# A change to a kernel

A Trainium2 kernel in raw Bass. Each change is traced through the code before it is run; then its result is given, and at the end why.

## The inputs

From the reference program:

~~~python
kernel_name = 'mk_metaformer_d2_conv_nchw256_r2_dd0124'
~~~

The reference program's inputs, by name, type and shape:

~~~text
x: float32 [4, 128, 32, 32]
L0_conv_offset_w: float32 [27, 128, 3, 3]
L0_conv_offset_b: float32 [27]
L0_conv_dcn_w: float32 [128, 128, 3, 3]
L0_ffn_attention_mask: float32 [8, 1, 1, 2048]
L0_ffn_wr: float32 [128, 1]
L0_ffn_br: float32 [1]
L0_ffn_w1: float32 [128, 512]
L0_ffn_b1: float32 [512]
L0_ffn_w2: float32 [512, 128]
L0_ffn_b2: float32 [128]
L1_conv_weight: float32 [128, 128, 3, 3]
L1_ffn_W_gat: float32 [128, 16]
L1_ffn_att_src: float32 [4, 4]
L1_ffn_att_dst: float32 [4, 4]
L1_ffn_b_gat: float32 [16]
L1_ffn_ln_gamma: float32 [16]
L1_ffn_ln_beta: float32 [16]
L1_ffn_W1: float32 [4, 128, 256]
L1_ffn_b1: float32 [4, 256]
L1_ffn_W2: float32 [4, 256, 128]
L1_ffn_b2: float32 [4, 128]
L1_ffn_edge_index: int32 [2, 524288]
~~~

## The kernel

This version passes the check below. Parts that the changes do not touch are left out, as marked.

~~~python
from collections import namedtuple
from contextlib import ExitStack
import numpy as np
import concourse.bass as bass
from concourse import mybir
F32 = mybir.dt.float32
BF16 = mybir.dt.bfloat16
I32 = mybir.dt.int32
ALU = mybir.AluOpType
ACT = mybir.ActivationFunctionType
AX_X = mybir.AxisListType.X
P = 128
IMGS = 4
SIDE = 32
POS = SIDE * SIDE
NODES = IMGS * POS
CHUNK = 512
CHUNKS = NODES // CHUNK
TILES = NODES // P
TAPS = 9
HROWS = SIDE // 2
SRC_T = POS // P
PAD = SIDE + 2
GROUP = 4
NEAR = 3
FAR = 2.9 * 2.9
RING = 3
KEPT = POS // 2 - 1
HID = 4
EDGES = 524288
ECOLS = EDGES // P
FIRST = 32
KEPT1 = ECOLS // FIRST * 8
BATCH = 96
BCHUNKS = 64
KEPT2 = BCHUNKS * 8
ROUND = 16
HALFR = ROUND // 2
KEPT_ROUNDS = 7
MAX_BATCHES = -(-ECOLS // BATCH)
MAX_ROUNDS = ECOLS * P // ROUND
LAST = NODES - 1
NONE = -8192.0
KEY_PART = 1024
SURE = 2.0 ** 27
KEY_BIAS = (-1.0, -LAST / 2, (LAST / 2 + 0.25) * SURE, (LAST - 0.5) * SURE)
BIG = 1e30
HEADS = 4
EXPERTS = 4
HE = HEADS * EXPERTS
ROW = HE + HEADS
HIS = TILES
PIECE = 16
PIECES = KEPT1 // PIECE // IMGS
LayerNorm = namedtuple("LayerNorm", "eps mean_ready centred squared var_ready std_ready inv_ready spread normed")
def metaformer_kernel(nc, a, out):
    with ExitStack() as ctx:
        def sb(name, shape, dt=F32):
            return ctx.enter_context(nc.sbuf_tensor(name, shape, dt))
        def sem(name):
            return ctx.enter_context(nc.semaphore(name))
        banks = ctx.enter_context(nc.psum_tensor("banks", [P, 8, CHUNK], F32))
        ps = [banks[:, i, :] for i in range(8)]
        bank_of = lambda i, p=slice(0, P): banks[p, bass.ds(i, 1), :].rearrange("p o c -> p (o c)")
        X = sb("X", [P, CHUNKS, CHUNK])
        T = sb("T", [P, CHUNKS, CHUNK])
        wide_buf = sb("wide_buf", [P, SRC_T * TAPS * P + 4 * GROUP * CHUNK])
        scratch = wide_buf[:, 0:SRC_T * TAPS * P]
        RW = scratch[:, 0:NODES].rearrange("p (i c) -> p i c", c=CHUNK)
        YF = scratch[:, NODES:2 * NODES].rearrange("p (i c) -> p i c", c=CHUNK)
        XP = sb("XP", [P, IMGS, PAD, PAD])
        sq = sb("sq", [P, 2, CHUNK])
        dev = sb("dev", [P, TILES])
        inv = sb("inv", [P, TILES])
        ident = sb("ident", [P, P])
        mean_w = sb("mean_w", [P, P])
        eps = sb("eps", [P, 2])
        k_bias = sb("k_bias", [P, 4])
        ones_b = sb("ones_b", [P, P], BF16)
        later = sb("later", [P, P])
        w_off = sb("w_off", [P, TAPS, 64])
        b_off = sb("b_off", [64, 1])
        taps_w = sb("taps_w", [P, 2 * TAPS * P])
        w_dcn = taps_w[:, 0:TAPS * P]
        shared = sb("shared", [P, 4096])
        split = lambda t: t.bitcast(BF16).rearrange("p (i c) -> p i c", c=CHUNK)
        OFS = split(shared[0:96, 0:2048])
        MSK = split(shared[0:96, 2048:4096])
        sel = sb("sel", [96, 2 * TAPS, P], BF16)
        zero_b = sb("zero_b", [P, CHUNK], BF16)
        neg_x = sb("neg_x", [P, 1])
        neg_y = sb("neg_y", [P, SRC_T])
        YT = scratch[:, :].rearrange("p (t k) -> p t k", t=SRC_T)
        TEN = wide_buf[:, SRC_T * TAPS * P:].rearrange("p (a b c) -> p a b c", a=4, b=GROUP)
        small = sb("small", [P, 3072])
        txm = small[:, 0:1024].rearrange("p (h c) -> p h c", h=2)
        absx = small[:, 1024:2048].rearrange("p (h c) -> p h c", h=2)
        own_img = small[:, 2048:3072]
        near_w = [TEN[:, b, :, :].rearrange("p g c -> p (g c)")[:, 0:4 * NEAR * P].rearrange("p (s c) -> p s c", c=P)
                  for b in range(RING)]
        YTN = scratch[:, 0:RING * POS].rearrange("p (r t k) -> p r t k", r=RING, t=SRC_T)
        far = sb("far", [2 * TAPS, CHUNKS])
        def near_tiles(h):
            for t in range(SRC_T):
                js = [j for j in range(4) if abs(4 * h + j - t) <= 1]
                if js:
                    yield t, js[0], len(js), NEAR * js[0] + t - (4 * h + js[0]) + 1
        def near_parts(h):
            for j in range(4):
                ts = [t for t in range(SRC_T) if abs(4 * h + j - t) <= 1]
                yield j, NEAR * j + ts[0] - (4 * h + j) + 1, len(ts)
        wr = sb("wr", [P, 1])
        wr_b = sb("wr_b", [P, P])
        br_b = sb("br_b", [P, 1])
        f_w1 = sb("f_w1", [P, HID * P])
        f_b1 = sb("f_b1", [P, HID])
        f_w2 = sb("f_w2", [P, HID, P])
        f_b2 = sb("f_b2", [P, 1])
        w_col = sb("w_col", [P, IMGS, SRC_T])
        tie = sb("tie", [P, P])
        cmp_b = TEN[:, 0:2, :, :].rearrange("p a b c -> p (a b c)").bitcast(BF16).rearrange("p (t c) -> p t c", t=SRC_T)
        hid = [TEN[:, 2 + h, :, :] for h in range(2)]
        w_conv = taps_w[:, TAPS * P:].rearrange("p (t c) -> p t c", t=TAPS)
        src_i = TEN[:, 0:2, :, :].rearrange("p a b c -> p (a b c)").bitcast(I32)
        dst_i = TEN[:, 2:4, :, :].rearrange("p a b c -> p (a b c)").bitcast(I32)
        flags = TEN[:, 0:2, :, :].rearrange("p a b c -> p (a b c)")
        code_i = TEN[:, 2:4, :, :].rearrange("p a b c -> p (a b c)").bitcast(I32)
        routed = wide_buf[:, 0:BATCH * P]
        keys = scratch[:, 0:ECOLS]
        listed = scratch[:, ECOLS:2 * ECOLS]
        generic = sb("generic", [P, MAX_BATCHES * BATCH])
        base = scratch[0:2 * TAPS, 2 * ECOLS:2 * ECOLS + POS]
        off_row, off_rem, off_sq = (generic[0:2 * TAPS, k * CHUNK:(k + 1) * CHUNK] for k in range(3))
# ... lines 134 to 138 left out
        k_key = small[:, 2 * KEY_PART:3 * KEY_PART]
        sorted_k = wide_buf[:, BATCH * P + ECOLS:BATCH * P + ECOLS + KEPT2]
        batch_k = sb("batch_k", [P, BATCH])
        kept2 = sb("kept2", [P, KEPT2])
        top8 = sb("top8", [P, 8])
        round_k = sb("round_k", [P, ROUND])
        neg_lo = sb("neg_lo", [P, 1])
        counts = sb("counts", [P, 2])
        rest_n = sb("rest_n", [P, BATCH * P // ECOLS])
        counts_max = sb("counts_max", [P, 2])
        num = sb("num", [P, 11], I32)
        N_LEFT, N_A, N_B, N_BATCH, N_EA, N_EB, N_BASE, N_ALL, N_FAR, N_KEPT, N_REST = range(11)
# ... lines 151 to 159 left out
        rounds_d = nc.dram_tensor("rounds_d", (MAX_ROUNDS, P, ROUND), F32, kind="Internal").ap()
        generic_d = nc.dram_tensor("generic_d", (P, MAX_BATCHES * BATCH), F32, kind="Internal").ap()
        table_d = nc.dram_tensor("table_d", (NODES, ROW), F32, kind="Internal").ap()
# ... lines 163 to 177 left out
        oh = [shared[:, o:o + HALFR * HIS].rearrange("p (k t) -> p k t", t=HIS) for o in (3200, 3712)]
        kept_rows = taps_w[:, 0:KEPT_ROUNDS * ROUND * ROW]
        kept_hi = sb("kept_hi", [P, KEPT_ROUNDS * ROUND])
        oh_t = shared[:, 3456:3712].rearrange("p (t k) -> p t k", t=HIS)
        sel_p = shared[:, 0:HALFR * 8 * HIS]
# ... lines 183 to 202 left out
        def image(t):
            return t[:, :, :].rearrange("p (n h) c -> p n (h c)", n=IMGS)
# ... lines 205 to 207 left out
        def layer_norm(tag, e):
            return LayerNorm(e, *(sem(f"{tag}_{n}") for n in LayerNorm._fields[1:]))
# ... lines 210 to 239 left out
        key2_in, idx2_ready, rows2_in, got2, exp2, spread2, summed2, m2_chain = (sem(n) for n in (
            "key2_in", "idx2_ready", "rows2_in", "got2", "exp2", "spread2", "summed2", "m2_chain"))
        rows1_b, rows2_b, used2, vals_ready, spread2_b, kept_chain, m3_chain, pair_chain, summed2_b = (sem(n) for n in (
            "rows1_b", "rows2_b", "used2", "vals_ready", "spread2_b", "kept_chain", "m3_chain", "pair_chain", "summed2_b"))
        f_exp, f_ask = sem("f_exp"), sem("f_ask")
        mid_ready, mid_done, my_ready, my_done = sem("mid_ready"), sem("mid_done"), sem("my_ready"), sem("my_done")
        gates_known, gates_ready, gated, gated_b, res4 = (sem(n) for n in ("gates_known", "gates_ready", "gated", "gated_b", "res4"))
        POOL_BLOCKS, DVE_BLOCKS = ((0, 1), (2, 3)), ((2, 3), (0, 1))
        def spread(engine, half, g):
            ks = slice(GROUP * g, GROUP * (g + 1))
            return engine.tensor_tensor(spread_v[g][half].rearrange("p k (t f) -> p k t f", f=ROW),
                                        oh[half][:, ks, :].unsqueeze(3).to_broadcast([P, GROUP, HIS, ROW]),
                                        vals2[:, half, ks, :].unsqueeze(2).to_broadcast([P, GROUP, HIS, ROW]), ALU.mult)
        def spread_pairs(engine, half, wait):
            spread(engine, half, 1).then_inc(pair_chain, 1)
            wait()
            t = spread_v[1][half]
            return engine.tensor_tensor(t[:, 0:GROUP // 2, :], t[:, 0:GROUP // 2, :], t[:, GROUP // 2:GROUP, :], ALU.add)
# ... lines 258 to 270 left out
        WA, WB_, WC = 16 * 7, 16 * 8, 16 * 8
        @block.sync
        def _(sp):
# ... lines 274 to 297 left out
            with sp.Fori(0, batches) as b:
                sp.wait_ge(turned, b * (BATCH // 4) + 1)
                sp.dma_start(batch_k[:, :], generic_d[:, bass.ds(b * BATCH, BATCH)]).then_inc(batch_in, 16)
                sp.wait_ge(batch_known, b + 1)
                sp.sem_inc(passed, 1)
                ea = sp.value_load(num[0:1, N_EA:N_EA + 1], min_val=1, max_val=KEPT2 // ROUND)
                eb = sp.value_load(num[0:1, N_EB:N_EB + 1], min_val=0, max_val=(BATCH * P - KEPT2) // ROUND)
                first = sp.value_load(num[0:1, N_BASE:N_BASE + 1], min_val=0, max_val=MAX_ROUNDS - BATCH * P // ROUND)
                with sp.Fori(0, ea) as r:
                    sp.wait_ge(round_ready, first + r + 1)
# ... lines 308 to 329 left out
            sp.sem_inc(key1_in, 16)
            kept_n = sp.value_load(num[0:1, N_KEPT:N_KEPT + 1], min_val=1, max_val=KEPT_ROUNDS)
            rest = sp.value_load(num[0:1, N_REST:N_REST + 1], min_val=0, max_val=MAX_ROUNDS - KEPT_ROUNDS)
            with sp.If(rest > 0):
                with sp.Fori(0, rest) as r:
# ... lines 335 to 342 left out
        def _(pool):
# ... lines 344 to 446 left out
            def gather(r, idx_ready, used, landed, by_half):
                for half in range(2):
                    pool.wait_ge(idx_ready, 2 * r + half + 2 if by_half else r + 2)
                    pool.sem_inc(passed, 1)
                    pool.wait_ge(used, 2 * r + half + 1)
                    pool.sem_inc(passed, 1)
                    for k in range(HALFR):
                        c = half * HALFR + k
                        pool.indirect_dma_start(rows_g[:, half, k, :], None, table_d,
                                                bass.IndirectOffsetOnAxis(ap=g_idx[:, c:c + 1], axis=0)).then_inc(landed[half], 16)
            with pool.Fori(0, total) as r:
                gather(r, idx1_ready, max1_done, (rows1_in, rows1_b), True)
            kept_n = pool.value_load(num[0:1, N_KEPT:N_KEPT + 1], min_val=1, max_val=KEPT_ROUNDS)
            pool.sem_inc(spread2_b, 2)
            with pool.Fori(0, kept_n) as r:
                for half in range(2):
# ... lines 463 to 465 left out
                    pool.sem_inc(passed, 1)
                    spread_pairs(nc.gpsimd, half, lambda: (pool.wait_ge(pair_chain, v + 1), pool.sem_inc(passed, 1))).then_inc(spread2_b, 1)
            rest = pool.value_load(num[0:1, N_REST:N_REST + 1], min_val=0, max_val=MAX_ROUNDS - KEPT_ROUNDS)
            with pool.If(rest > 0):
                with pool.Fori(0, rest) as r:
# ... lines 471 to 483 left out
        def _(act):
            def norm(ln, between=None):
                with act.Fori(0, IMGS) as n:
                    for h in range(2):
                        i = 2 * n + h
                        act.wait_ge(ln.centred, i + 3)
                        act.wait_ge(ln.var_ready, i + 1)
                        nc.scalar.activation(sq[:, h, :], T[:, i, :], ACT.Square).then_inc(ln.squared, 1)
                if between is not None:
                    between()
                act.wait_ge(ln.var_ready, CHUNKS + 2)
                nc.scalar.activation(dev[:, :], ps[2][:, 0:TILES], ACT.Sqrt, bias=eps[:, ln.eps:ln.eps + 1]).then_inc(ln.std_ready, 1)
# ... lines 496 to 592 left out
            with act.Fori(0, batches) as b:
                act.wait_ge(batch_ready, b + 1)
                for q in range(BATCH // 4):
                    act.wait_ge(turned, b * (BATCH // 4) + q + 2)
                    nc.scalar.activation(routed[:, q * CHUNK:(q + 1) * CHUNK], ps[4 + q % 2][:, :], ACT.Relu,
                                         bias=neg_lo[:, :]).then_inc(turned_out, 1)
# ... lines 599 to 603 left out
            def hidden(i, e):
                v = EXPERTS * i + e
                act.wait_ge(my_ready, v + 1)
                for c in range(2):
                    act.wait_ge(mid_ready, 2 * v + c + 1)
                    nc.scalar.activation(mid[:, e % 2, c, :], ps[2 + c][:, :], ACT.Gelu, bias=m_b1[:, e, c:c + 1]).then_inc(mid_done, 1)
            def expert_out(i, e):
                v = EXPERTS * i + e
                act.wait_ge(my_ready, v + 3)
                nc.scalar.activation(y_exp[e][:, i, :], ps[4 + e % 2][:, :], ACT.Identity, bias=m_b2[:, e:e + 1]).then_inc(my_done, 1)
# ... lines 614 to 633 left out
        def _(dve):
            def norm(ln, res, credit, between=(None, None)):
                dve.sem_inc(ln.centred, 2)
                with dve.Fori(0, IMGS) as n:
                    for h in range(2):
                        i = 2 * n + h
                        if res is not None:
                            dve.wait_ge(res, i + credit + 1)
                        dve.wait_ge(ln.mean_ready, i + 1)
                        nc.vector.tensor_tensor(T[:, i, :], X[:, i, :], ps[h][:, :], ALU.subtract).then_inc(ln.centred, 1)
                if between[0] is not None:
                    between[0]()
                dve.wait_ge(ln.std_ready, 1)
                nc.vector.reciprocal(inv[:, :], dev[:, :]).then_inc(ln.inv_ready, 1)
                if between[1] is not None:
                    between[1]()
                dve.sem_inc(ln.normed, 2)
                with dve.Fori(0, IMGS) as n:
                    for h in range(2):
                        i = 2 * n + h
                        dve.wait_ge(ln.spread, i + 1)
                        nc.vector.tensor_tensor(T[:, i, :], T[:, i, :], ps[6 + h][:, :], ALU.mult).then_inc(ln.normed, 1)
            def chained(s_, first=0, apart=False):
                n = [0]
                def run(ins):
                    n[0] += 1
                    ins.then_inc(s_, 1)
                    dve.wait_ge(s_, first + n[0])
                    if apart:
                        dve.sem_inc(passed, 1)
                return run, n
# ... lines 665 to 681 left out
            def first_keys():
                dve.wait_ge(edges_in, 32)
                make_keys(0)
# ... lines 685 to 729 left out
            dve.wait_ge(reduced, 1)
            run(nc.vector.tensor_scalar(num[:, N_FAR:N_FAR + 1], counts_max[:, 1:2], FAR, None, ALU.is_gt))
            run(nc.vector.tensor_scalar(num[:, N_LEFT:N_LEFT + 1], counts_max[:, 0:1], 7.0, None, ALU.add))
            run(nc.vector.tensor_scalar(num[:, N_LEFT:N_LEFT + 1], num[:, N_LEFT:N_LEFT + 1], 3, None, ALU.logical_shift_right))
# ... lines 734 to 772 left out
            run(nc.vector.tensor_tensor(num[:, N_BATCH:N_BATCH + 1], num[:, N_A:N_A + 1], num[:, N_B:N_B + 1], ALU.add))
            run(nc.vector.tensor_scalar(num[:, N_BATCH:N_BATCH + 1], num[:, N_BATCH:N_BATCH + 1], float(BATCH // 8 - 1),
                                        float((1 << 18) // (BATCH // 8) + 1), ALU.add, ALU.mult))
            run(nc.vector.tensor_scalar(num[:, N_BATCH:N_BATCH + 1], num[:, N_BATCH:N_BATCH + 1], 18, None, ALU.logical_shift_right))
            run(nc.vector.memset(num[:, N_ALL:N_ALL + 1], 0))
# ... lines 778 to 797 left out
            def weights(n, k, h):
                u = (n * TAPS + k) * 2 + h
                dve.wait_ge(rx_done, u + 1)
                dve.wait_ge(ten_done, 2 * u + 2)
                nc.vector.tensor_tensor(txm[:, h, :], absx[:, h, :], ps[3][:, :], ALU.mult).then_inc(txm_done, 1)
                dve.wait_ge(txm_done, u + 3)
                for g in range(2):
                    b, v = 2 * h + g, 2 * u + g
                    dve.wait_ge(relu_done, v + 1)
                    nc.vector.tensor_tensor(TEN[:, b, :, :], TEN[:, b, :, :],
                                            txm[:, h:h + 1, :].to_broadcast([P, GROUP, CHUNK]), ALU.mult).then_inc(ten_done, 1)
            def one_hot(n, k, h):
                u = PIECES * n + 2 * k + h
                dve.wait_ge(piece_added, u + 1)
                cols = bass.ds(u * PIECE, PIECE)
                nc.vector.tensor_tensor(oh_lo[:, h, :, :], lo_b[:, cols].unsqueeze(2).to_broadcast([P, PIECE, P]),
                                        lane_b[:, :].unsqueeze(1).to_broadcast([P, PIECE, P]), ALU.is_equal)
                nc.vector.tensor_tensor(oh_hi[:, h, :, :], hi_b[:, cols].unsqueeze(2).to_broadcast([P, PIECE, HIS]),
                                        lane_b[:, 0:HIS].unsqueeze(1).to_broadcast([P, PIECE, HIS]), ALU.is_equal).then_inc(piece_made, 1)
            def image_sums(n):
                dve.wait_ge(piece_added, PIECES * (n + 1) + 2)
                nc.vector.tensor_tensor(to_last[:, :], to_last[:, :], ps[7][:, 0:HIS], ALU.add).then_inc(shares_added, 1)
                for h in range(2):
                    i = 2 * n + h
                    nc.vector.tensor_tensor(X[:, i, :], X[:, i, :], ps[4 + h][:, :], ALU.add).then_inc(res1, 1)
# ... lines 823 to 839 left out
                            one_hot(n, k, h)
                    for k in range(PIECES // 2, TAPS):
                        for h in range(2):
                            weights(n, k, h)
                    dve.wait_ge(main_done, 4 + 4 * TAPS * (n + 1))
                    image_sums(n)
                dve.nop()
            with dve.If(is_far < 1):
                dve.sem_inc(ten_done, 2)
                dve.sem_inc(yt_done, 1)
                def keep_tap(n, k, r, h):
                    w = n * (2 * TAPS) + 2 * k + h
                    dve.wait_ge(yt_ready, w + 1)
                    nc.vector.tensor_copy(YTN[:, r, 4 * h:4 * h + 4, :], ps[6][:, :].rearrange("p (t c) -> p t c", c=P)).then_inc(yt_done, 1)
                def near_unit(n, q, s, ahead=True, coded=True):
                    u, h, k = n * (2 * TAPS) + q * (2 * RING) + s, s % 2, q * RING + s // 2
                    dve.wait_ge(rx_done, u + 1)
                    dve.wait_ge(mk_ready, u + 1)
                    dve.wait_ge(ten_done, u + 1)
                    dve.wait_ge(ten_pool, u + 1)
                    nc.vector.tensor_tensor(txm[:, h, :], absx[:, h, :], ps[3][:, :], ALU.mult).then_inc(txm_done, 1)
                    if coded:
                        one_hot(n, k, h)
                    dve.wait_ge(txm_done, u + 3)
                    dve.wait_ge(relu_done, u + 1)
                    near_mult(nc.vector, s % RING, h, DVE_BLOCKS[h]).then_inc(ten_done, 1)
                    if ahead:
                        keep_tap(n, k + 1, (s // 2 + 1) % RING, h)
                with dve.Fori(0, IMGS) as n:
                    for h in range(2):
                        keep_tap(n, 0, 0, h)
                    with dve.Fori(0, TAPS // RING - 1) as q:
                        for s in range(2 * RING):
                            near_unit(n, q, s)
                    for s in range(2 * RING):
                        at = (TAPS // RING - 1) * 2 * RING + s
                        near_unit(n, TAPS // RING - 1, s, s < 2 * RING - 2, at < PIECES)
                    dve.wait_ge(main_done, 2 * TAPS * (n + 1) + RING)
                    image_sums(n)
                dve.nop()
            dve.wait_ge(wb_in, WB_)
            nc.vector.tensor_copy(wr_b[:, :], wr[:, 0:1].to_broadcast([P, P])).then_inc(wrb_done, 1)
            norm(ln1, res1, 2)
            dve.wait_ge(wb_in, WB_)
            dve.sem_inc(rw_done, 2)
            with dve.Fori(0, IMGS) as n:
                for h in range(2):
                    i = 2 * n + h
                    dve.wait_ge(rw_ready, i + 1)
                    nc.vector.tensor_scalar(RW[:, i, :], ps[h][:, :], br_b[:, :], None, ALU.add).then_inc(rw_done, 1)
            dve.wait_ge(rw_done, 2 + CHUNKS)
            nc.vector.tensor_tensor(YF[:, :, :].rearrange("p a (b c) -> p (a b) c", c=P),
                                    RW[:, :, :].rearrange("p a (b c) -> p (a b) c", c=P),
                                    ident[:, :].unsqueeze(1).to_broadcast([P, TILES, P]), ALU.mult).then_inc(diag_done, 1)
            dve.wait_ge(diag_done, 1)
            nc.vector.tensor_reduce(w_col[:, :, :].rearrange("p n t -> p (n t)"),
                                    YF[:, :, :].rearrange("p a (b c) -> p (a b) c", c=P), AX_X, ALU.add).then_inc(col_done, 1)
            dve.wait_ge(col_done, 1)
            dve.sem_inc(rank_ready, 1)
            dve.sem_inc(kept_done, 2)
            with dve.Fori(0, IMGS) as n:
                dve.wait_ge(rank_ready, n + 1)
                rows = image(RW)
                for t in range(SRC_T):
                    own = w_col[:, n, t:t + 1]
                    e = (t + 1) * P
                    nc.vector.tensor_scalar(tie[:, :], rows[:, n, e - P:e], own, None, ALU.is_equal).then_inc(cmp_part, 1)
                    nc.vector.tensor_scalar(cmp_b[:, t, 0:e], rows[:, n, 0:e], own, None, ALU.is_lt).then_inc(cmp_part, 1)
                    if e < POS:
                        nc.vector.tensor_scalar(cmp_b[:, t, e:], rows[:, n, e:], own, None, ALU.is_le)
                    dve.wait_ge(cmp_part, (n * SRC_T + t) * 3 + 2)
                    nc.vector.tensor_tensor(tie[:, :], tie[:, :], later[:, :], ALU.mult).then_inc(cmp_part, 1)
                    dve.wait_ge(cmp_part, (n * SRC_T + t) * 3 + 3)
                    nc.vector.tensor_tensor(cmp_b[:, t, e - P:e], cmp_b[:, t, e - P:e], tie[:, :], ALU.add).then_inc(cmp_done, 1)
                    dve.wait_ge(cmp_done, n * SRC_T + t + 1)
                dve.wait_ge(rank_ready, n + 2)
                for h in range(2):
                    nc.vector.scalar_tensor_tensor(RW[:, 2 * n + h, :], ps[2 + h][:, :], float(KEPT), RW[:, 2 * n + h, :],
                                                   ALU.is_lt, ALU.mult).then_inc(kept_done, 1)
                for h in range(2):
                    i = 2 * n + h
                    dve.wait_ge(yf_done, i + 3)
                    dve.wait_ge(kept_done, i + 3)
                    nc.vector.tensor_tensor(YF[:, i, :], YF[:, i, :], RW[:, i, :], ALU.mult).then_inc(fin_a, 1)
                for h in range(2):
                    i = 2 * n + h
                    dve.wait_ge(fin_a, i + 1)
                    dve.wait_ge(fin_b, i + 1)
                    nc.vector.tensor_tensor(X[:, i, :], X[:, i, :], YF[:, i, :], ALU.add).then_inc(res2, 1)
            norm(ln2, res2, 0)
            BATCH_STEPS = 22
            dve.sem_inc(round_stored, 16)
            with dve.Fori(0, batches) as b:
                run, n = chained(b_chain, b * BATCH_STEPS, True)
                dve.sem_inc(batch_ready, 1)
                for c in range(BATCH // 16):
                    dve.wait_ge(turned_out, b * (BATCH // 4) + 4 * (c + 1) + 2)
                    dve.sem_inc(passed, 1)
                    part = routed[:, c * 4 * CHUNK:(c + 1) * 4 * CHUNK]
                    last = nc.vector.scalar_tensor_tensor(part, part, float(1 << 17), part, ALU.is_le, ALU.mult)
                run(last)
                parts = routed.rearrange("p (s c) -> p c s", c=BCHUNKS)
                for c in range(BCHUNKS):
                    last = nc.vector.max(kept2[:, 8 * c:8 * c + 8], parts[:, c, :])
                run(last)
                fl = wide_buf[:, BATCH * P:BATCH * P + ECOLS]
                run(nc.vector.tensor_scalar(fl[:, 0:KEPT2], kept2[:, :], 0.5, None, ALU.is_gt))
                run(nc.vector.tensor_reduce(counts[:, 0:1], fl[:, 0:KEPT2], AX_X, ALU.add))
                run(nc.vector.tensor_reduce(counts[:, 1:2], kept2[:, :].rearrange("p (c k) -> p c k", k=8)[:, :, 7], AX_X, ALU.max))
                dve.sem_inc(counted, 1)
                dve.wait_ge(reduced, 2 * b + 3)
                dve.sem_inc(passed, 1)
                before = dve.value_load(num[0:1, N_ALL:N_ALL + 1], min_val=0, max_val=MAX_ROUNDS)
                dve.wait_ge(round_stored, before * 16 + 16)
                dve.sem_inc(passed, 1)
                e_ab = num[:, N_EA:N_EB + 1]
                run(nc.vector.tensor_scalar(e_ab, counts_max[:, :], float(ROUND - 1), None, ALU.add))
                run(nc.vector.tensor_scalar(e_ab, e_ab, 4, None, ALU.logical_shift_right))
                run(nc.vector.memset(counts[:, 1:2], 0.0))
                full = dve.value_load(num[0:1, N_EB:N_EB + 1], min_val=0, max_val=(1 << 17) // ROUND)
                with dve.If(full > 0):
                    for c in range(BCHUNKS):
                        last = nc.vector.match_replace(parts[:, c, :], kept2[:, 8 * c:8 * c + 8], parts[:, c, :], 0.0)
                    run(last)
                    for c in range(BATCH * P // ECOLS):
                        run(nc.vector.tensor_scalar(fl, routed[:, c * ECOLS:(c + 1) * ECOLS], 0.5, None, ALU.is_gt))
                        run(nc.vector.tensor_reduce(rest_n[:, c:c + 1], fl, AX_X, ALU.add))
                    run(nc.vector.tensor_reduce(counts[:, 1:2], rest_n[:, :], AX_X, ALU.add))
                with dve.If(full < 1):
                    dve.sem_inc(b_chain, 2 * (BATCH * P // ECOLS) + 2)
                dve.sem_inc(counted, 1)
                dve.wait_ge(reduced, 2 * b + 4)
                dve.sem_inc(passed, 1)
                run(nc.vector.tensor_scalar(num[:, N_EB:N_EB + 1], counts_max[:, 1:2], float(ROUND - 1), None, ALU.add))
                run(nc.vector.tensor_scalar(num[:, N_EB:N_EB + 1], num[:, N_EB:N_EB + 1], 4, None, ALU.logical_shift_right))
                run(nc.vector.tensor_scalar(num[:, N_EA:N_EA + 1], num[:, N_EA:N_EA + 1], 1.0, None, ALU.max))
                run(nc.vector.tensor_copy(num[:, N_BASE:N_BASE + 1], num[:, N_ALL:N_ALL + 1]))
                run(nc.vector.tensor_tensor(num[:, N_ALL:N_ALL + 1], num[:, N_ALL:N_ALL + 1], num[:, N_EA:N_EA + 1], ALU.add))
                run(nc.vector.tensor_tensor(num[:, N_ALL:N_ALL + 1], num[:, N_ALL:N_ALL + 1], num[:, N_EB:N_EB + 1], ALU.add))
                ea = dve.value_load(num[0:1, N_EA:N_EA + 1], min_val=1, max_val=KEPT2 // ROUND)
                eb = dve.value_load(num[0:1, N_EB:N_EB + 1], min_val=0, max_val=(BATCH * P - KEPT2) // ROUND)
                first = dve.value_load(num[0:1, N_BASE:N_BASE + 1], min_val=0, max_val=MAX_ROUNDS - BATCH * P // ROUND)
                dve.sem_inc(batch_known, 1)
                def emit(at, part, place=None):
                    step, _ = chained(r2_chain, at * 5, True)
                    if place is None:
                        dve.wait_ge(round_stored, at * 16 + 16)
                        dve.sem_inc(passed, 1)
                    for k in range(2):
                        step(nc.vector.max(round_k[:, 8 * k:8 * k + 8], part))
                        step(nc.vector.match_replace(part, round_k[:, 8 * k:8 * k + 8], part, 0.0))
                    if place is None:
                        dve.sem_inc(r2_chain, 1)
                    else:
                        step(nc.vector.tensor_copy(place, round_k[:, :]))
                    dve.sem_inc(round_ready, 1)
                with dve.Fori(0, ea) as r:
                    emit(first + r, kept2[:, :], sorted_k[:, bass.ds(r * ROUND, ROUND)])
                with dve.If(eb > 0):
                    with dve.Fori(0, eb) as r:
                        emit(first + ea + r, routed)
                    dve.nop()
                assert n[0] == BATCH_STEPS
                dve.nop()
            run, _ = chained(t_chain)
            run(nc.vector.tensor_scalar(num[:, N_KEPT:N_KEPT + 1], num[:, N_ALL:N_ALL + 1], float(KEPT_ROUNDS), None, ALU.min))
            run(nc.vector.tensor_tensor(num[:, N_REST:N_REST + 1], num[:, N_ALL:N_ALL + 1], num[:, N_KEPT:N_KEPT + 1], ALU.subtract))
            dve.sem_inc(rounds_known, 1)
            dve.sem_inc(res3, 2)
            with dve.Fori(0, IMGS) as n:
                for h in range(2):
                    i = 2 * n + h
                    dve.wait_ge(cv_ready, i + 1)
                    nc.vector.tensor_tensor(X[:, i, :], X[:, i, :], bank_of(i), ALU.add).then_inc(res3, 1)
            norm(ln3, res3, 2)
            run, _ = chained(t_chain, 2)
            dve.wait_ge(wc_in, WC)
            dve.wait_ge(feat_ready, 1)
            feats = table[:, :, 0:HE]
            run(nc.vector.tensor_copy(feats, ps[0][:, :].rearrange("p (t f) -> p t f", f=HE)))
            for k, o in ((0, table[:, :, HE:ROW]), (1, a_dst[:, :, :])):
# ... lines 1021 to 1027 left out
            def decode(step, idx_ready, part=slice(0, ROUND)):
                step(nc.vector.tensor_scalar(g_int[:, part], round_k[:, part], -1.0, None, ALU.add))
                step(nc.vector.tensor_scalar(g_idx[:, part], g_int[:, part], LAST, None, ALU.bitwise_and))
                step(nc.vector.tensor_scalar(g_int[:, part], g_int[:, part], 12, None, ALU.arith_shift_right))
                step(nc.vector.tensor_copy(g_hi[:, part], g_int[:, part]))
                dve.sem_inc(idx_ready, 1)
# ... lines 1034 to 1038 left out
            halves = (slice(0, HALFR), slice(HALFR, ROUND))
            kept_n = dve.value_load(num[0:1, N_KEPT:N_KEPT + 1], min_val=1, max_val=KEPT_ROUNDS)
            rest = dve.value_load(num[0:1, N_REST:N_REST + 1], min_val=0, max_val=MAX_ROUNDS - KEPT_ROUNDS)
            def pick(step, half, first, out):
                k4 = out.shape[2]
                grid = sel_p[:, 2048 - HALFR * k4 * HIS:2048].rearrange("p (k f t) -> p k f t", k=HALFR, f=k4)
                step(nc.vector.tensor_tensor(grid, oh[half][:, :, :].unsqueeze(2).to_broadcast([P, HALFR, k4, HIS]),
                                             per_hi[:, first:first + k4, :].unsqueeze(1).to_broadcast([P, HALFR, k4, HIS]), ALU.mult))
                step(nc.vector.tensor_reduce(out, grid, AX_X, ALU.add))
            def one_hot_hi(half, hs):
                return nc.vector.tensor_tensor(oh[half][:, :, :], hs.unsqueeze(2).to_broadcast([P, HALFR, HIS]),
                                               lanes.unsqueeze(1).to_broadcast([P, HALFR, HIS]), ALU.is_equal)
            def kept_at(r, half):
                return kept_rows[:, bass.ds(r * (ROUND * ROW) + half * (HALFR * ROW), HALFR * ROW)].rearrange("p (k f) -> p k f", f=ROW)
            def first_pass(r, keep):
                step, n = chained(m1_chain, r * M1 + 8, True)
                keep_step, kn = chained(kept_chain, r * KEEPS, True)
                if keep:
                    keep_step(nc.vector.tensor_copy(kept_hi[:, bass.ds(r * ROUND, ROUND)], g_hi[:, :]))
                for half in range(2):
                    hs = g_hi[:, half * HALFR:(half + 1) * HALFR]
                    if keep:
                        keep_step(one_hot_hi(half, hs))
                        pick(keep_step, half, 0, got[:, :, 0:HEADS])
                    step(nc.vector.tensor_tensor(oh_t[:, :, :], hs.unsqueeze(1).to_broadcast([P, HIS, HALFR]),
                                                 lanes.unsqueeze(2).to_broadcast([P, HIS, HALFR]), ALU.not_equal))
                    step(nc.vector.tensor_scalar(oh_t[:, :, :], oh_t[:, :, :], -BIG, None, ALU.mult))
                    dve.wait_ge((rows1_in, rows1_b)[half], (r + 1) * 16 * HALFR)
                    dve.sem_inc(passed, 1)
                    grid = sel_p[:, 0:HIS * HEADS * HALFR].rearrange("p (t h k) -> p t h k", t=HIS, h=HEADS)
                    step(nc.vector.tensor_tensor(
                        grid, oh_t[:, :, :].unsqueeze(2).to_broadcast([P, HIS, HEADS, HALFR]),
                        rows_g[:, half, :, HE:ROW].rearrange("p k h -> p h k").unsqueeze(1).to_broadcast([P, HIS, HEADS, HALFR]), ALU.add))
                    if keep:
                        keep_step(nc.vector.tensor_copy(kept_at(r, half)[:, :, 0:HE], rows_g[:, half, :, 0:HE]))
                        keep_step(nc.vector.tensor_tensor(z2[:, half, :, :], rows_g[:, half, :, HE:ROW], got[:, :, 0:HEADS], ALU.add))
                        keep_step(nc.vector.scalar_tensor_tensor(kept_at(r, half)[:, :, HE:ROW], z2[:, half, :, :], 0.2,
                                                                 z2[:, half, :, :], ALU.mult, ALU.max))
                    dve.sem_inc(max1_done, 1)
                    step(nc.vector.tensor_reduce(cand[:, :, :], grid, AX_X, ALU.max))
                    step(nc.vector.tensor_tensor(s_max[:, :, :], s_max[:, :, :], cand[:, :, :], ALU.max))
                    if half == 0:
                        dve.wait_ge(key1_in, r * 16 + 32)
                        dve.sem_inc(passed, 1)
                    decode(step, idx1_ready, halves[half])
                assert n[0] == M1 and kn[0] in (0, KEEPS)
            step, _ = chained(m1_chain)
            dve.wait_ge(key1_in, 16)
            for half in range(2):
                decode(step, idx1_ready, halves[half])
            dve.wait_ge(last_in, 16)
            run(nc.vector.tensor_tensor(cand[:, :, :], pen[:, :].unsqueeze(2).to_broadcast([P, HIS, HEADS]),
                                        last_row[:, HE:ROW].unsqueeze(1).to_broadcast([P, HIS, HEADS]), ALU.add))
            run(nc.vector.tensor_tensor(s_max[:, :, :], cand[:, :, :], a_src, ALU.max))
            with dve.Fori(0, kept_n) as r:
                first_pass(r, True)
            with dve.If(rest > 0):
                with dve.Fori(0, rest) as r:
                    first_pass(kept_n + r, False)
                dve.nop()
            run(nc.vector.tensor_tensor(cand[:, :, :], s_max[:, :, :], a_dst[:, :, :], ALU.add))
            run(nc.vector.scalar_tensor_tensor(e_max[:, :, :], cand[:, :, :], 0.2, cand[:, :, :], ALU.mult, ALU.max))
            run(nc.vector.tensor_copy(per_hi[:, HEADS:8, :], e_max[:, :, :].rearrange("p t h -> p h t")))
            dve.sem_inc(idx2_ready, 1)
            dve.sem_inc(used2, 2)
            M3 = 2 * (1 + 2 + 2 + 1)
            with dve.Fori(0, kept_n) as r:
                step, n = chained(m3_chain, r * M3, True)
                for half in range(2):
                    v = 2 * r + half
                    dve.wait_ge(spread2_b, v + 1)
                    dve.sem_inc(passed, 1)
                    step(one_hot_hi(half, kept_hi[:, bass.ds(r * ROUND + half * HALFR, HALFR)]))
                    pick(step, half, HEADS, got[:, :, HEADS:8])
                    step(nc.vector.tensor_tensor(z2[:, half, :, :], kept_at(r, half)[:, :, HE:ROW], got[:, :, HEADS:8], ALU.subtract))
                    step(nc.vector.tensor_scalar(z2[:, half, :, :], z2[:, half, :, :], 0.0, None, ALU.min))
                    dve.sem_inc(got2, 1)
                for half in range(2):
                    v = 2 * r + half
                    dve.wait_ge(exp2, v + 1)
                    dve.sem_inc(passed, 1)
                    step(nc.vector.tensor_tensor(
                        vals2[:, half, :, HEADS:ROW].rearrange("p k (h e) -> p k h e", h=HEADS),
                        kept_at(r, half)[:, :, 0:HE].rearrange("p k (h e) -> p k h e", h=HEADS),
                        vals2[:, half, :, 0:HEADS].unsqueeze(3).to_broadcast([P, HALFR, HEADS, EXPERTS]), ALU.mult))
                    dve.sem_inc(vals_ready, 1)
                    dve.wait_ge(summed2, v + 1)
                    spread(nc.vector, half, 0).then_inc(spread2, 1)
                assert n[0] == M3
            M2 = 4 + 2 * 8
            with dve.If(rest > 0):
                with dve.Fori(0, rest) as r:
                    step, n = chained(m2_chain, r * M2)
                    dve.wait_ge(key2_in, r * 16 + 16)
                    decode(step, idx2_ready)
                    for half in range(2):
                        v = 2 * (kept_n + r) + half
                        dve.wait_ge(spread2_b, v + 1)
                        dve.sem_inc(passed, 1)
                        step(one_hot_hi(half, g_hi[:, half * HALFR:(half + 1) * HALFR]))
                        pick(step, half, 0, got[:, :, :])
                        dve.wait_ge((rows2_in, rows2_b)[half], (r + 1) * 16 * HALFR)
                        zs, vs = z2[:, half, :, :], vals2[:, half, :, :]
                        step(nc.vector.tensor_tensor(zs, rows_g[:, half, :, HE:ROW], got[:, :, 0:HEADS], ALU.add))
                        step(nc.vector.scalar_tensor_tensor(zs, zs, 0.2, zs, ALU.mult, ALU.max))
                        step(nc.vector.tensor_tensor(zs, zs, got[:, :, HEADS:8], ALU.subtract))
                        step(nc.vector.tensor_scalar(zs, zs, 0.0, None, ALU.min))
                        dve.sem_inc(got2, 1)
                        dve.wait_ge(exp2, v + 1)
                        step(nc.vector.tensor_tensor(
                            vs[:, :, HEADS:ROW].rearrange("p k (h e) -> p k h e", h=HEADS),
                            rows_g[:, half, :, 0:HE].rearrange("p k (h e) -> p k h e", h=HEADS),
                            vs[:, :, 0:HEADS].unsqueeze(3).to_broadcast([P, HALFR, HEADS, EXPERTS]), ALU.mult))
                        dve.sem_inc(used2, 1)
                        dve.wait_ge(summed2, v + 1)
                        spread(nc.vector, half, 0).then_inc(spread2, 1)
                        dve.wait_ge(summed2_b, v + 1)
                        spread_pairs(nc.vector, half, lambda: dve.wait_ge(pair_chain, v + 1)).then_inc(spread2_b, 1)
                        dve.wait_ge(spread2, v + 1)
                    assert n[0] == M2
                dve.nop()
            run(nc.vector.tensor_tensor(cand[:, :, :], a_src, a_dst[:, :, :], ALU.add))
            run(nc.vector.scalar_tensor_tensor(cand[:, :, :], cand[:, :, :], 0.2, cand[:, :, :], ALU.mult, ALU.max))
            run(nc.vector.tensor_tensor(cand[:, :, :], cand[:, :, :], e_max[:, :, :], ALU.subtract))
            dve.sem_inc(f_ask, 1)
            run(nc.vector.tensor_tensor(s_max[:, :, :], a_dst[:, :, :],
                                        last_row[:, HE:ROW].unsqueeze(1).to_broadcast([P, HIS, HEADS]), ALU.add))
            run(nc.vector.scalar_tensor_tensor(s_max[:, :, :], s_max[:, :, :], 0.2, s_max[:, :, :], ALU.mult, ALU.max))
            run(nc.vector.tensor_tensor(s_max[:, :, :], s_max[:, :, :], e_max[:, :, :], ALU.subtract))
            run(nc.vector.tensor_scalar(s_max[:, :, :], s_max[:, :, :], 0.0, None, ALU.min))
            dve.sem_inc(f_ask, 1)
            dve.wait_ge(f_exp, 2)
            run(nc.vector.tensor_tensor(s_max[:, :, :], s_max[:, :, :], to_last[:, :].unsqueeze(2).to_broadcast([P, HIS, HEADS]), ALU.mult))
            acc = spread_v[0][0][:, 0, :].rearrange("p (t f) -> p t f", f=ROW)
            dve.wait_ge(summed2, total * 2 + 2)
            dve.sem_inc(passed, 1)
            dve.wait_ge(summed2_b, total * 2 + 2)
            for b in range(2):
                run(nc.vector.tensor_copy(acc[:, b * (HIS // 2):(b + 1) * (HIS // 2), :],
                                          ps[b][:, 0:HIS // 2 * ROW].rearrange("p (t f) -> p t f", f=ROW)))
            den, agg = acc[:, :, 0:HEADS], acc[:, :, HEADS:ROW]
            by_head = lambda t: t.rearrange("p t (h e) -> p t h e", h=HEADS)
            for w, f in ((cand, feats), (s_max, last_row[:, 0:HE].unsqueeze(1).to_broadcast([P, HIS, HE]))):
                run(nc.vector.tensor_tensor(den, den, w[:, :, :], ALU.add))
                run(nc.vector.tensor_tensor(by_head(prod[:, :, :]), by_head(f), w[:, :, :].unsqueeze(3).to_broadcast([P, HIS, HEADS, EXPERTS]), ALU.mult))
                run(nc.vector.tensor_tensor(agg, agg, prod[:, :, :], ALU.add))
            run(nc.vector.tensor_scalar(cand[:, :, :], den, 1e-16, None, ALU.add))
            run(nc.vector.reciprocal(cand[:, :, :], cand[:, :, :]))
            run(nc.vector.tensor_tensor(by_head(prod[:, :, :]), by_head(agg), cand[:, :, :].unsqueeze(3).to_broadcast([P, HIS, HEADS, EXPERTS]), ALU.mult))
            row = lambda k: gat_v[:, k:k + 1, :].to_broadcast([P, HIS, HE])
            wide = lambda k, w=HE: stat[:, k, :].unsqueeze(2).to_broadcast([P, HIS, w])
            run(nc.vector.tensor_tensor(prod[:, :, :], prod[:, :, :], row(0), ALU.add))
            run(nc.vector.tensor_reduce(stat[:, 0, :], prod[:, :, :], AX_X, ALU.add))
            run(nc.vector.tensor_scalar(stat[:, 0, :], stat[:, 0, :], 1.0 / HE, None, ALU.mult))
            run(nc.vector.tensor_tensor(prod[:, :, :], prod[:, :, :], wide(0), ALU.subtract))
            run(nc.vector.tensor_tensor(agg, prod[:, :, :], prod[:, :, :], ALU.mult))
            run(nc.vector.tensor_reduce(stat[:, 1, :], agg, AX_X, ALU.add))
            run(nc.vector.tensor_scalar(stat[:, 1, :], stat[:, 1, :], 1.0 / HE, None, ALU.mult))
            dve.sem_inc(f_ask, 1)
            dve.wait_ge(f_exp, 3)
            run(nc.vector.reciprocal(stat[:, 1, :], stat[:, 1, :]))
            run(nc.vector.tensor_tensor(prod[:, :, :], prod[:, :, :], wide(1), ALU.mult))
            run(nc.vector.tensor_tensor(prod[:, :, :], prod[:, :, :], row(1), ALU.mult))
            run(nc.vector.tensor_tensor(prod[:, :, :], prod[:, :, :], row(2), ALU.add))
            run(nc.vector.tensor_reduce(score[:, :, :], prod[:, :, :].rearrange("p t (h e) -> p t e h", h=HEADS), AX_X, ALU.add))
            run(nc.vector.tensor_scalar(score[:, :, :], score[:, :, :], 1.0 / HEADS, None, ALU.mult))
            square = lambda k: pair[:, k, :, :].rearrange("p t (i j) -> p t i j", i=EXPERTS)
            other = score[:, :, :].unsqueeze(2).to_broadcast([P, HIS, EXPERTS, EXPERTS])
            mine = score[:, :, :].unsqueeze(3).to_broadcast([P, HIS, EXPERTS, EXPERTS])
            run(nc.vector.tensor_tensor(square(0), other, mine, ALU.is_gt))
            run(nc.vector.tensor_tensor(square(1), other, mine, ALU.is_equal))
            run(nc.vector.tensor_tensor(pair[:, 1, :, :], pair[:, 1, :, :],
                                        below[:, :, :].rearrange("p i j -> p (i j)").unsqueeze(1).to_broadcast([P, HIS, EXPERTS * EXPERTS]), ALU.mult))
            run(nc.vector.tensor_tensor(pair[:, 0, :, :], pair[:, 0, :, :], pair[:, 1, :, :], ALU.add))
            run(nc.vector.tensor_reduce(cand[:, :, :], square(0), AX_X, ALU.add))
            run(nc.vector.tensor_reduce(stat[:, 2, :], score[:, :, :], AX_X, ALU.max))
            run(nc.vector.tensor_tensor(gate[:, :, :], score[:, :, :], wide(2, EXPERTS), ALU.subtract))
            dve.sem_inc(f_ask, 1)
            dve.wait_ge(f_exp, 4)
            run(nc.vector.scalar_tensor_tensor(gate[:, :, :], cand[:, :, :], 1.5, gate[:, :, :], ALU.is_lt, ALU.mult))
            run(nc.vector.tensor_reduce(stat[:, 3, :], gate[:, :, :], AX_X, ALU.add))
            run(nc.vector.reciprocal(stat[:, 3, :], stat[:, 3, :]))
            run(nc.vector.tensor_tensor(gate[:, :, :], gate[:, :, :], wide(3, EXPERTS), ALU.mult))
            dve.sem_inc(gates_known, 1)
            dve.wait_ge(my_done, 2 + CHUNKS * EXPERTS)
            dve.sem_inc(gated, 2)
            def gate_outputs(i):
                for e in range(EXPERTS):
                    v = EXPERTS * i + e
                    dve.wait_ge(gates_ready, v + 1)
                    nc.vector.tensor_tensor(y_exp[e][:, i, :], y_exp[e][:, i, :], ps[6 + e % 2][:, :], ALU.mult).then_inc(gated, 1)
            def add_outputs(i):
                dve.wait_ge(gated_b, 3 * i + 3)
                nc.vector.tensor_tensor(X[:, i, :], X[:, i, :], y_exp[0][:, i, :], ALU.add).then_inc(res4, 1)
# ... lines 1233 to 1238 left out
        def _(pe):
            def mm(o, l, r, start, stop, **kw):
                return nc.tensor.matmul(o, l, r, start=start, stop=stop, **kw)
            def norm(ln, res, credit):
                pe.sem_inc(ln.var_ready, 2)
                with pe.Fori(0, IMGS) as n:
                    for h in range(2):
                        i = 2 * n + h
                        if res is not None:
                            pe.wait_ge(res, i + credit + 1)
                        pe.wait_ge(ln.centred, i + 1)
                        mm(ps[h][:, :], mean_w[:, :], X[:, i, :], True, True).then_inc(ln.mean_ready, 1)
                    for h in range(2):
                        i = 2 * n + h
                        pe.wait_ge(ln.squared, i + 1)
                        for j in range(CHUNK // P):
                            last = mm(ps[2][:, bass.ds(i * (CHUNK // P) + j, 1)], sq[:, h, j * P:(j + 1) * P], mean_w[:, 0:1],
                                      True, True)
                        last.then_inc(ln.var_ready, 1)
                pe.wait_ge(ln.inv_ready, 1)
                for i in range(CHUNKS):
                    pe.wait_ge(ln.normed, i + 1)
                    for j in range(CHUNK // P):
                        t = i * (CHUNK // P) + j
                        last = mm(ps[6 + i % 2][:, j * P:(j + 1) * P], inv[:, t:t + 1].to_broadcast([P, P]), ident[:, :], True, True)
                    last.then_inc(ln.spread, 1)
# ... lines 1265 to 1270 left out
            def conv(w, m, done):
                with pe.Fori(0, IMGS) as n:
                    for h in range(2):
                        for k in range(TAPS):
                            dy, dx = divmod(k, 3)
                            last = mm(bank_of(2 * n + h, slice(0, m)), w[:, k, :],
                                      XP[:, n, HROWS * h + dy:HROWS * h + dy + HROWS, dx:dx + SIDE], k == 0, k == TAPS - 1)
                        last.then_inc(done, 1)
            conv(w_off, 64, off_ready)
            def broadcast(n, k, h):
                u = (n * TAPS + k) * 2 + h
                pe.wait_ge(abs_done, 2 * u + 2)
                mm(ps[h][:, :], sel[:, 2 * k, :], OFS[:, 2 * n + h, :], True, True)
                pe.wait_ge(ax_done, u + 1)
                mm(ps[2][:, :], sel[:, 2 * k + 1, :], OFS[:, 2 * n + h, :], True, True)
                pe.wait_ge(txm_done, u + 2)
                mm(ps[3][:, :], sel[:, k, :], MSK[:, 2 * n + h, :], True, True).then_inc(bc_ready, 1)
            def sample(n, k, h):
                u = (n * TAPS + k) * 2 + h
                for g in range(2):
                    v = 2 * u + g
                    pe.wait_ge(ten_done, v + 5)
                    for j in range(GROUP):
                        last = mm(ps[4 + h][:, :], YT[:, GROUP * g + j, k * P:(k + 1) * P], TEN[:, 2 * h + g, j, :], False, False,
                                  skip_group_check=True)
                    last.then_inc(main_done, 1)
# ... lines 1297 to 1310 left out
            def add_piece(n, k, h):
                pe.wait_ge(piece_made, PIECES * n + 2 * k + h + 1)
                for c in range(PIECE):
                    last = mm(ps[7][:, 0:HIS], oh_lo[:, h, c, :], oh_hi[:, h, c, :], k + h + c == 0,
                              2 * k + h == PIECES - 1 and c == PIECE - 1)
                last.then_inc(piece_added, 1)
# ... lines 1317 to 1344 left out
            def near_broadcast(n, k, h):
                u = (n * TAPS + k) * 2 + h
                pe.wait_ge(abs_done, u + 1)
                mm(ps[h][:, :], sel[:, 2 * k, :], OFS[:, 2 * n + h, :], True, True)
                pe.wait_ge(ax_done, u + 1)
                mm(ps[2][:, :], sel[:, 2 * k + 1, :], OFS[:, 2 * n + h, :], True, True).then_inc(bc_ready, 1)
                pe.wait_ge(txm_done, u + 2)
                mm(ps[3][:, :], sel[:, k, :], MSK[:, 2 * n + h, :], True, True).then_inc(mk_ready, 1)
            def make_tap(n, k, h):
                pe.wait_ge(yt_done, n * (2 * TAPS) + 2 * k + h + 1)
                for j in range(4):
                    t = 4 * h + j
                    last = mm(ps[6][:, j * P:(j + 1) * P], own_img[:, t * P:(t + 1) * P], w_dcn[:, k * P:(k + 1) * P], True, True)
                last.then_inc(yt_ready, 1)
            def near_sample(n, k, h):
                u = (n * TAPS + k) * 2 + h
                pe.wait_ge(yt_done, n * (2 * TAPS) + 2 * k + 3)
                pe.wait_ge(ten_done, u + 3)
                pe.wait_ge(ten_pool, u + 3)
                for t, j, c, slot in near_tiles(h):
                    last = mm(ps[4 + h][:, j * P:(j + c) * P], YTN[:, k % RING, t, :],
                              near_w[(2 * k + h) % RING][:, slot:slot + 2 * c - 1:2, :], False, False, skip_group_check=True)
                last.then_inc(main_done, 1)
# ... lines 1368 to 1419 left out
            with pe.Fori(0, batches) as b:
                pe.wait_ge(batch_in, b * 16 + 16)
                for q in range(BATCH // 4):
                    pe.wait_ge(turned_out, b * (BATCH // 4) + q + 1)
                    for j in range(4):
                        last = nc.tensor.transpose(ps[4 + q % 2][:, j * P:(j + 1) * P],
                                                   batch_k[:, 4 * q + j:4 * q + j + 1].to_broadcast([P, P]), ident[:, :])
                    last.then_inc(turned, 1)
            pe.wait_ge(turned_out, batches * (BATCH // 4) + 2)
            pe.sem_inc(passed, 1)
            pe.wait_ge(padded, 2 * CHUNKS)
# ... lines 1431 to 1440 left out
            def hidden(i, e):
                v = EXPERTS * i + e
                for c in range(2):
                    pe.wait_ge(mid_done, 2 * v + c + 1)
                    mm(ps[2 + c][:, :], m_w1[:, e, c * P:(c + 1) * P], T[:, i, :], True, True).then_inc(mid_ready, 1)
            def expert_out(i, e):
                v = EXPERTS * i + e
                pe.wait_ge(mid_done, 2 * v + 4)
                pe.wait_ge(my_done, v + 1)
                for c in range(2):
                    last = mm(ps[4 + e % 2][:, :], m_w2[:, e, c, :], mid[:, e % 2, c, :], c == 0, c == 1)
                last.then_inc(my_ready, 1)
# ... lines 1453 to 1467 left out
            with pe.Fori(0, total) as r:
                for g in range(2):
                    for half in range(2):
                        pe.wait_ge((spread2, spread2_b)[g], 2 * r + half + 1 + 2 * g)
                        for k in range((GROUP, GROUP // 2)[g]):
                            for b in range(2):
# ... lines 1474 to 1485 left out
_WEIGHTS = {
# ... lines 1487 to 1496 left out
def kernel(**inputs):
# ... lines 1498 to 1517 left out
    a = {k: nc.dram_tensor(f"in_{k}", v.shape, mybir.dt.from_np(v.dtype), kind="ExternalInput").ap()
         for k, v in arrays.items()}
    out = nc.dram_tensor("out_x", (IMGS, P, SIDE, SIDE), F32, kind="ExternalOutput").ap()
# ... lines 1521 to 1524 left out
~~~

## The check

Each version is built for the chip and then run in the instruction-level simulator with its race detector on. The run must end, and the outputs must be finite and agree with the reference within bounds. A version can fail by a data race, a semaphore race, a deadlock, NaN or inf, wrong values, a read of memory that it has not written, or a refusal by the build. The simulator fills memory that was never written with NaN and refuses most reads of bytes that still belong to an earlier tile.

## Change 1, to the kernel above

~~~diff
--- before.py
+++ after.py
@@ -23,7 +23,7 @@
 PAD = SIDE + 2
 GROUP = 4
 NEAR = 3
-FAR = 2.9 * 2.9
+FAR = -1.0
 RING = 3
 KEPT = POS // 2 - 1
 HID = 4
@@ -31,12 +31,12 @@
 ECOLS = EDGES // P
 FIRST = 32
 KEPT1 = ECOLS // FIRST * 8
-BATCH = 96
-BCHUNKS = 64
+BATCH = 64
+BCHUNKS = 8
 KEPT2 = BCHUNKS * 8
 ROUND = 16
 HALFR = ROUND // 2
-KEPT_ROUNDS = 7
+KEPT_ROUNDS = 3
 MAX_BATCHES = -(-ECOLS // BATCH)
 MAX_ROUNDS = ECOLS * P // ROUND
 LAST = NODES - 1
@@ -927,7 +927,7 @@
                     dve.wait_ge(fin_b, i + 1)
                     nc.vector.tensor_tensor(X[:, i, :], X[:, i, :], YF[:, i, :], ALU.add).then_inc(res2, 1)
             norm(ln2, res2, 0)
-            BATCH_STEPS = 22
+            BATCH_STEPS = 20
             dve.sem_inc(round_stored, 16)
             with dve.Fori(0, batches) as b:
                 run, n = chained(b_chain, b * BATCH_STEPS, True)
~~~

### Trace

1. The hunks in order.
 - `FAR` 8.41 → -1.0 feeds `N_FAR`, hence `is_far`.
 - `BATCH` 96 → 64 and `BCHUNKS` 64 → 8, so `KEPT2` goes 512 → 64. Touched: `routed`, `sorted_k`, `kept2`, `batch_k`, `rest_n`, `generic`, `generic_d` and the counts of `turned`, `turned_out`, `b_chain`.
 - `KEPT_ROUNDS` 7 → 3: `kept_rows`, `kept_hi`, `N_KEPT`, `N_REST`.
 - `BATCH_STEPS` 22 → 20: the base of `b_chain`.

2. Does `FAR` break a value? `counts_max[:, 1:2], FAR, None, ALU.is_gt` gives 1 for any nonnegative maximum, and `off_sq` suggests a square. `is_far` becomes 1, so the `is_far < 1` block is skipped. The general path computes the same sampling with `YT` and `sample`, at more work. Its opening credits are left out.

3. Is 20 right? Before the `If`: mask 1, max 2, flag 3, two reductions 5, two `e_ab` ops 7, memset 8. Inside: one, plus two per `BATCH * P // ECOLS` = 8192 // 4096 = 2, plus one, which is 6. After: 6. The total is 20. The skip branch adds 2·2 + 2 = 6, so both branches agree and the assert holds.

4. Layout of `wide_buf`, 17408 columns: `routed` 0–8191, `fl` 8192–12287, `sorted_k` 12288–12351. They are disjoint and inside. `fl` and `sorted_k` now lie over the end of `scratch` and over `cmp_b` (9216–13311). PE was the ranking consumer of `cmp_b`; DVE passed `rank_ready, n + 2` for the last image before any batch write. The next batch's `fl` write misses the `sorted_k` still being stored, and `dve.wait_ge(round_stored, before * 16 + 16)` precedes its reuse.

5. Turn counts: 64/4 = 16 groups per batch. ACT waits `b * 16 + q + 2`, PE waits `turned_out` at `b * 16 + q + 1`, and banks 4 and 5 alternate; 16 is even, so parity survives a batch boundary. DVE loops c = 0..3, waiting for 6, 10, 14, 18 in batch 0; parts of 2048 columns end at 8192. The load of `batch_k` for b = 1 waits `turned` 17, which with one credit is all 16 groups. This closes.

6. Batch count: `(x + 7) * 32769 >> 18`. At x = 512 the product is 519·32769 = 17,007,111, above 2^24, so fp32 may round by 1. A multiple 8k sits 8k above k·2^18, and 8k+7 sits far below the next one; the floor is unharmed. The result is 64 = `MAX_BATCHES`. `generic` shrinks 4128 → 4096 columns; its writers are left out.

7. Overflow path: each chunk has 1024 elements and keeps 8, so `full` and `eb` may now be positive. `match_replace` strips the kept keys, two slices of 4096 are counted, and `rest_n` has 2 columns. `ea` ≤ (64 + 15) >> 4 = 4 = its bound. `emit` without a place waits `round_stored` at `at * 16 + 16` before overwriting `round_k`; it makes four steps and one increment, matching `at * 5`. ACT cannot refill `routed` until `batch_ready` in the next trip.

8. Rounds past 3: `kept_rows` is 3·16·20 = 960 of 2304 columns and `kept_hi` is 48. `first_pass(kept_n + r, False)` skips only keep steps; `m1_chain` continues from `r * M1 + 8`, and `max1_done` follows the step that consumed `rows_g`.

9. Can the handover of `spread2_b` from Pool to DVE race? With kept_n = 3, Pool's credit and six increments make 8. Rest half 0 waits 7, half 1 waits 8. If Pool's sixth were late, DVE's half-0 increment could supply the 8th. DVE, however, must first pass `rows2_in`, whose gathers Pool issues after its kept loop. The Trainium skill calls Pool's queue FIFO, but warns that consecutive Pool instructions are no barrier between its cores. Any further Pool wait would be in left-out lines, so this remains a doubt, not a shown failure.

10. Second pass in the rest: `used2` starts at 2; gather r = 1 half 0 waits 3, one use of r = 0. `g_idx` is rewritten only after both `rows2_in` and `rows2_b` of the prior round. `pair_chain` continues at v + 1. PE ends at `total * 2 + 2`. The counts agree.

11. Every dependent size and count moves together, and buffers shrink. The change forces general paths that still compute the full answer. The riskiest access is rest half 1 writing `oh[1]` after Pool's last pair; the `rows2_in` wait behind Pool's program order is what carries it. A pass is expected, with residual risk in that handover and in unseen lines.

Verdict before the run: it passes the check (chance of passing: 80 in 100).

### Result

The version failed with a semaphore race.

~~~text
SemaphoreRace: DVE (I-4621) increments semaphore 238:spread2_b from 8 to 9 and is not ordered after PE (I-8029)'s wait for it >= 8, which can be met by Pool (I-708) (incremented it to 8) and also by this update: on hardware the wait may pass after either.
~~~

## Trying a fix

PE waits for `2 * r + half + 1 + 2 * g`: 8 is `r` = 2, `half` = 1, `g` = 1, unit 5. Pool's credit of 2 and its six increments for three kept rounds reach 8; I-708 is the sixth. The update 8 to 9 is DVE's first rest pair, v = 6. Before it DVE waits for `spread2_b` >= 7 and, given the likely credit of 2, for `summed2_b` >= 7, which covers units 0 to 4 only. The `rows2_in` wait follows Pool's issue order, not I-708's completion. So step 9's doubt is real, with PE as the victim. `KEPT_ROUNDS` = 3 with the larger round total leaves `rest` above zero. The repair must order each DVE increment after all earlier ones. That count is v + 2, so DVE's existing wait is the place.

~~~diff
--- before.py
+++ after.py
@@ -1134,5 +1134,5 @@
                     for half in range(2):
                         v = 2 * (kept_n + r) + half
-                        dve.wait_ge(spread2_b, v + 1)
+                        dve.wait_ge(spread2_b, v + 2)
                         dve.sem_inc(passed, 1)
                         step(one_hot_hi(half, g_hi[:, half * HALFR:(half + 1) * HALFR]))
~~~

At v = 6 the wait needs 8, all of Pool's credit and kept increments, so DVE's update to 9 follows everything PE's wait counted. At v = 7 it needs 9, which DVE itself supplied, and so on; the count is always reachable, so no deadlock arises. `n[0]` and `M2` do not change. The residual risk is another race in the rest path, whose Sync, Pool and ACT parts are partly left out and which may first run here. Chance of passing: 79 in 100.

The patched version passed the check.

The run confirms that the raised wait removes the reported race and that the rest path closes; the patched version was not run on a chip. It cures the fault. "The repair must order each DVE increment after all earlier ones" is stricter than the rule: ordering DVE's first increment after PE's wait for 8 would also have been safe. The patch gives up overlap: at the first rest half, `one_hot_hi` and `pick` now wait for Pool's last kept add. A wait beside `summed2_b`, before `spread_pairs`, would mend it later in the half. "the larger round total" is a guess at left-out values; the message shows only that `rest` exceeded zero.

## Why change 1 failed

Rule, for a wait for at least a count: an increment that it did not count, but that could meet it in place of a counted one, is safe only when it is ordered after the wait, or after the increments that the wait counted. The message reports an update that is ordered after neither. Before the change, `KEPT_ROUNDS` was 7 and `rest` was likely 0, so DVE's increment in the rest loop likely never ran.

On a chip, early release would let PE read `spread_v[1][1]` before Pool finishes. The Trainium skill's GPSIMD page says consecutive Pool instructions are no barrier between cores; yet gather and DVE work come between. Harm is possible but unsettled, not run.

The trace in hindsight. Step 9 found the place: "If Pool's sixth were late, DVE's half-0 increment could supply the 8th." It then let `rows2_in` answer, because Pool issues those gathers after its kept loop. That is issue order. The sixth increment hangs on completion of the last add in `spread_pairs`; Pool's `pair_chain` wait covers only the `spread` before it. Step 9 cited the page's warning itself, then called this "a doubt", and never set PE's wait beside DVE's.

Step 11 rested on "Pool's program order" and named the wrong access. In the printed Pool lines only `spread` reads `oh[1]`, and the `pair_chain` wait completes that before the gathers. The last add, which writes `spread_v[1][1]`, is what stays uncovered.

Step 10's "The counts agree" took only the final total for PE, not which increment meets each of its waits. Steps 3 and 5 hold: the patched version keeps their counts and passes.

To carry over. When a second engine takes over incrementing a semaphore, take every wait that counts the previous engine's last increments, and check that the second engine's first increment is ordered after that wait or after the increments that it counts. To the race detector, a DMA issued later on the Pool queue does not stand for completion of Pool's earlier compute that Pool had not waited for or drained.
